# A change to a kernel

A Trainium2 kernel in raw Bass. Each change is traced through the code before it is run; then its result is given, and at the end why.

## The inputs

From the reference program:

~~~python
kernel_name = 'mk_seq_preln_d2_jaxref_r4_a28b4e'
~~~

The reference program's inputs, by name, type and shape:

~~~text
L0_attn_x: float32 [8, 512, 256]
L0_attn_Wqkv: float32 [768, 256]
L0_attn_bqkv: float32 [768]
L0_attn_Wproj: float32 [256, 256]
L0_attn_bproj: float32 [256]
L0_ffn_gate_w: float32 [256, 8]
L0_ffn_w1: float32 [8, 256, 1024]
L0_ffn_b1: float32 [8, 1024]
L0_ffn_w2: float32 [8, 1024, 256]
L0_ffn_b2: float32 [8, 256]
L1_attn_W_Q: float32 [16, 256, 1]
L1_attn_W_K: float32 [16, 256, 1]
L1_attn_W_V: float32 [16, 256, 64]
L1_attn_W_O: float32 [256, 64, 16]
L1_attn_ln1_w: float32 [256]
L1_attn_ln1_b: float32 [256]
L1_attn_ln2_w: float32 [256]
L1_attn_ln2_b: float32 [256]
L1_attn_W1: float32 [256, 1024]
L1_attn_b1: float32 [1024]
L1_attn_W2: float32 [1024, 256]
L1_attn_b2: float32 [256]
L1_ffn_router_w: float32 [256, 64]
L1_ffn_router_b: float32 [64]
L1_ffn_w1: float32 [64, 256, 64]
L1_ffn_b1: float32 [64, 64]
L1_ffn_w2: float32 [64, 64, 256]
L1_ffn_b2: float32 [64, 256]
L1_ffn_sw1: float32 [2, 256, 512]
L1_ffn_sb1: float32 [2, 512]
L1_ffn_sw2: float32 [2, 512, 256]
L1_ffn_sb2: float32 [2, 256]
~~~

## The kernel

This version passes the check below. Parts that the changes do not touch are left out, as marked.

~~~python
from contextlib import ExitStack
import numpy as np
import concourse.bass as bass
from concourse import mybir
F32 = mybir.dt.float32
F32R = mybir.dt.float32r
BF16 = mybir.dt.bfloat16
I32 = mybir.dt.int32
U32 = mybir.dt.uint32
ALU = mybir.AluOpType
ACT = mybir.ActivationFunctionType
AX = mybir.AxisListType
P = 128
B, S, D = 8, 512, 256
TOKENS = B * S
NT = TOKENS // P
TB = S // P
KC = D // P
# ... lines 19 to 25 left out
        self.sem = ctx.enter_context(nc.semaphore(name))
        self.name, self.per_turn, self.base, self.n = name, per_turn, base, 0
    def tick(self, amount=1):
        self.n += amount
        return amount
    def at(self, count, turn=None):
        return (0 if turn is None else turn * self.per_turn) + (self.base + count)
# ... lines 33 to 53 left out
        def sb(name, shape, dt=F32):
            return ctx.enter_context(nc.sbuf_tensor("a0_" + name, shape, dt))
        def ps(name, shape=(P, 512), dt=F32):
            return ctx.enter_context(nc.psum_tensor("a0_" + name, list(shape), dt))
        def sig(name, per_turn=0):
            return Signal(ctx, nc, "a0_" + name, per_turn)
# ... lines 60 to 70 left out
        stats, mv = sb("stats", [P, NT, 6]), sb("mv", [P, NT, 2])
        var, rstd, newton, half, ones = (sb(n_, [P, NT]) for n_ in ("var", "rstd", "newton", "half", "ones"))
# ... lines 73 to 75 left out
        turned = sb("turned", [P, 2, H0, DH0])
# ... lines 77 to 96 left out
        ring = [ps(f"ring{k}", (P, 2 * S)) for k in range(3)]
# ... lines 98 to 125 left out
        loaded, w_split = sig("loaded"), sig("w_split")
        stat_step, refined = sig("stat_step"), sig("refined")
# ... lines 128 to 143 left out
        def turns(engine, prepare, body, finish):
            prepare()
            body(0, 0, False, True)
            with engine.Fori(0, (B - 2) // 2) as i:
                body(i * 2 + 1, 1, True, True)
                body(i * 2 + 2, 0, True, True)
            body(B - 1, 1, True, False)
            finish()
# ... lines 152 to 193 left out
                    sp.dma_start(const_raw[rows, 0, u, :], t["ident"][cut, :]).then_inc(loaded.sem, loaded.tick(16))
# ... lines 195 to 218 left out
            def body(s, m, before, more):
                if more:
                    add_bias(s + 1)
                    stack(s + 1, 1 - m, range(TB))
                    turn_step.close()
# ... lines 224 to 546 left out
def route0_phase(nc, g, t):
    with ExitStack() as ctx:
        def sb(name, shape, dt=F32):
            return ctx.enter_context(nc.sbuf_tensor("r0_" + name, shape, dt))
        def sig(name, per_turn=0, base=0):
            return Signal(ctx, nc, "r0_" + name, per_turn, base)
        gate_raw = sb("gate_raw", [P, KC, E0])
        gate_hi, gate_lo = sb("gate_hi", [P, KC, E0], F32R), sb("gate_lo", [P, KC, E0], F32R)
        tri_raw, tri, ones = sb("tri_raw", [P, P]), sb("tri", [P, P], BF16), sb("ones", [P, P], BF16)
        expert_ids, slot_ids = sb("expert_ids", [P, NT, E0]), sb("slot_ids", [1, MAPPED, E0])
        stats, mv = sb("stats", [P, NT, 6]), sb("mv", [P, NT, 2])
# ... lines 558 to 566 left out
        first = sb("first", [P, NT])
        both = [sb(f"both{k}", [P, NT, E0], BF16) for k in range(3)]
# ... lines 569 to 571 left out
        row_f, over = sb("row_f", [P, NT]), sb("over", [1, MAPPED])
# ... lines 573 to 576 left out
        loaded, split = sig("loaded"), sig("split")
        mean_var, rstd_ready, stat_step = sig("mean_var"), sig("rstd_ready"), sig("stat_step")
# ... lines 579 to 581 left out
        route_step, picked, ranked, rows_ready = sig("route_step"), sig("picked"), sig("ranked"), sig("rows_ready")
# ... lines 583 to 793 left out
def experts0_phase(nc, g, t):
    with ExitStack() as ctx:
        def sb(name, shape, dt=F32):
            return ctx.enter_context(nc.sbuf_tensor("e0_" + name, shape, dt))
        def sig(name, per_turn=0, base=0):
            return Signal(ctx, nc, "e0_" + name, per_turn, base)
        w1, w2 = sb("w1", [P, KC, F0]), sb("w2", [P, FC0, D])
        w1_parts = [[sb(f"w1_{part}{k}", [P, KC, F0], F32R) for part in ("hi", "lo")] for k in range(2)]
        w2_parts = [[sb(f"w2_{part}{k}", [P, FC0, D], F32R) for part in ("hi", "lo")] for k in range(2)]
        b1, b2 = [sb(f"b1_{k}", [P, FC0]) for k in range(2)], [sb(f"b2_{k}", [P, D]) for k in range(2)]
# ... lines 804 to 809 left out
        h_ps = ctx.enter_context(nc.psum_tensor("e0_h_ps", [P, FC0 * SLOT_TOKENS], F32))
# ... lines 811 to 926 left out
        def _(act):
# ... lines 928 to 931 left out
            with act.Fori(0, TURNS) as i:
                for k in range(2):
                    act.wait_ge(rest_loaded[k].sem, rest_loaded[k].at(48 * k, i))
                    for b in range(BANKS):
                        act.wait_ge(h_done.sem, h_done.at(k * BANKS + b + 1, i))
                        act.wait_ge(h_lo.sem, h_lo.at((k - 1) * BANKS + b + 1, i))
                        for f in range(PER_BANK * b, PER_BANK * (b + 1)):
                            at = f * SLOT_TOKENS
                            act.activation(h[:, f, :], h_ps[:, at:at + SLOT_TOKENS], ACT.Gelu,
                                           bias=b1[k][:, f:f + 1]).then_inc(h_ready.sem, h_ready.tick())
# ... lines 942 to 986 left out
HC = HD1 // P
F1 = 1024
FC1 = F1 // P
COS_EPS = 1e-6
def attention1_phase(nc, g, t):
    with ExitStack() as ctx:
        def sb(name, shape, dt=F32):
            return ctx.enter_context(nc.sbuf_tensor("a1_" + name, shape, dt))
        def ps(name):
            return ctx.enter_context(nc.psum_tensor("a1_" + name, [P, S], F32))
        def sig(name, per_turn=0, base=0):
            return Signal(ctx, nc, "a1_" + name, per_turn, base)
        QUAD = 32
        ROWS = QUAD + H1
        parts = lambda name, shape: [sb(f"{name}_{part}", shape, F32R) for part in ("hi", "lo")]
        wqk, wv, wo = parts("wqk", [P, KC, 2, ROWS]), parts("wv", [P, KC, HD1]), parts("wo", [P, HC, D])
        w1, w2 = parts("w1", [P, KC, F1]), parts("w2", [P, FC1, D])
        scale1, shift1, scale2, shift2 = (sb(n_, [P, KC]) for n_ in ("scale1", "shift1", "scale2", "shift2"))
# ... lines 1005 to 1011 stand in the diff
        nothing, two_rows = sb("nothing", [P, P], F32R), sb("two_rows", [P, P], F32R)
        b2_raw, b2_rows = sb("b2_raw", [1, D]), sb("b2_rows", [P, 2, D], F32R)
        stats, mv = sb("stats", [P, NT, 6]), sb("mv", [P, NT, 2])
# ... lines 1015 to 1020 left out
        zn = sb("zn", [P, TB, D])
        yT = sb("yT", [P, KC, S])
        front_T = [parts(f"frontT{m}", [P, KC, S]) for m in range(2)]
        back_T = parts("backT", [P, KC, S])
# ... lines 1025 to 1036 stand in the diff
        loaded, piece_hi, split = sig("loaded"), sig("piece_hi"), sig("split")
        staged = [sig(f"staged{k}") for k in range(3)]
# ... lines 1039 to 1047 stand in the diff
                3), sig("refined2", 12)
        x_plus = sig("x_plus", TB)
        znB, trB, yB_full, yB_hi, yB_lo = sig("znB", TB), sig("trB", KC), sig("yB_full", KC), sig("yB_hi", KC), sig("yB_lo", KC)
        up_done, hid_ready, hid_hi, hid_lo, down_done = (sig(n_, FC1) for n_ in ("up_done", "hid_ready", "hid_hi", "hid_lo",
                "down_done"))
        added = sig("added", TB, 1)
        block = ctx.enter_context(nc.Block())
# ... lines 1055 to 1072 stand in the diff
                (scale1[:, :], t["ln1_w"][:, :]), (shift1[:, :], t["ln1_b"][:, :]),
                (scale2[:, :], t["ln2_w"][:, :]), (shift2[:, :], t["ln2_b"][:, :]),
                (b1[:, :], t["b1_1"][:, :]), (b2_raw[:, :], t["b2_1"].unsqueeze(0)),
                (both[:, :], t["both"][:, :]), (phase[:, :], t["phase"][:, :]),
            ):
                sp.dma_start(dst, src).then_inc(loaded.sem, loaded.tick(16))
# ... lines 1079 to 1083 left out
            def store_rows(s, m):
                sp.wait_ge(rows_ready.sem, rows_ready.at(1, s))
                for j in range(2):
                    rows = slice(j * QUAD, j * QUAD + H1)
                    sp.dma_start(rows_store[m, j], trig[rows, 1, :]).then_inc(rows_stored.sem, rows_stored.tick(16))
                    sp.dma_start(rows_store[m, 2 + j], den[rows, :]).then_inc(rows_stored.sem, rows_stored.tick(16))
                sp.wait_ge(rows_stored.sem, rows_stored.at(64, s))
            def spread_rows(s, m, c):
                k = c % RINGS
                for e in range(2):
                    row = rows_store[m, :, 2 * c + e, :].unsqueeze(0).broadcast_to([DH1, 4, S])
                    sp.dma_start(spread[k][e * DH1:(e + 1) * DH1, :, :], row).then_inc(spread_landed[k].sem, 16)
            def store_tokens(s):
# ... lines 1097 to 1123 stand in the diff
                if n >= RING:
                    pool.wait_ge(combined.sem, combined.at(2 * (n - RING + 1)))
                for k in range(2):
                    pool.indirect_dma_start(
                        out=got(n, k), out_offset=None, in_=t["sorted_y"][:, :],
                        in_offset=bass.IndirectOffsetOnAxis(ap=g.row[k][:, n:n + 1],
# ... lines 1130 to 1132 left out
            def refine(s):
                pool.wait_ge(seeded2.sem, seeded2.at(3, s))
                refined2.n = 0
                rsqrt_refine(pool, refined2, s, rstd2[:, :], half2[:, :], newton2[:, :], three_halves[:, 0, 0:TB])
            def residual(s):
                for n in range(TB):
# ... lines 1139 to 1172 stand in the diff
            dve.memset(b2_rows[:, :, :].bitcast(F32), 0.0).then_inc(stat_step.sem, stat_step.tick())
            dve.memset(two_rows[:, :].bitcast(F32), 0.0).then_inc(stat_step.sem, stat_step.tick())
            dve.wait_ge(stat_step.sem, stat_step.at(stat_step.n))
            for k in range(2):
                dve.memset(two_rows[k * QUAD:k * QUAD + 1, :].bitcast(F32), 1.0).then_inc(stat_step.sem, stat_step.tick())
            def low_weights(pieces):
                for m in pieces:
                    _, _, c, n = BIG[m]
                    dve.wait_ge(piece_hi.sem, piece_hi.at(m + 1))
                    dve.tensor_tensor(part_of(m, 1), raw(m, c, n), part_of(m, 0), ALU.subtract).then_inc(split.sem, split.tick())
# ... lines 1183 to 1205 left out
            for k in range(2):
                dve.tensor_tensor(b2_rows[QUAD:QUAD + 1, k, :], b2_raw[:, :], b2_rows[0:1, 0, :],
                                  ALU.subtract).then_inc(stat_step.sem, stat_step.tick())
            dve.wait_ge(stat_step.sem, stat_step.at(stat_step.n))
            dve.wait_ge(refined.sem, refined.at(12))
            dve.tensor_tensor(minus[:, :], mv[:, :, 0], rstd[:, :], ALU.mult).then_inc(stat_step.sem, stat_step.tick())
            dve.wait_ge(stat_step.sem, stat_step.at(stat_step.n))
            dve.tensor_scalar(minus[:, :], minus[:, :], -1.0, None, ALU.mult).then_inc(stat_step.sem, stat_step.tick())
            dve.wait_ge(stat_step.sem, stat_step.at(stat_step.n))
            token = lambda ap, s, n: ap[:, bass.ds(s * TB + n, 1)]
# ... lines 1216 to 1222 stand in the diff
                    c = int(at[3])
                    dve.wait_ge(yF_hi.sem, yF_hi.at(c + 1, s))
                    dve.tensor_tensor(front_T[m][1][:, c, :], yT[:, c, :], front_T[m][0][:, c, :],
                                      ALU.subtract).then_inc(yF_lo.sem, yF_lo.tick())
                if at == "keys":
                    dve.wait_ge(trig_ready.sem, trig_ready.at(1, s))
                    dve.tensor_tensor_scan(run[0:ROWS, :], ones[0:ROWS, :].broadcast_to([ROWS, S]), trig[:, 1, :], 0.0,
                                           ALU.mult, ALU.add).then_inc(front_step.sem, front_step.tick())
                    dve.wait_ge(front_step.sem, front_step.at(1, s))
# ... lines 1232 to 1243 stand in the diff
                    back_step.n = seeded2.n = 0
                    dve.wait_ge(wo_done.sem, wo_done.at(HC, s))
                    for n in range(TB):
                        dve.scalar_tensor_tensor(out=mixed[:, n, :], in0=g.x[:, s * TB + n, :], scalar=token(rstd, s, n),
                                                 in1=tile_of(wo_ps, n),
                                                 op0=ALU.mult, op1=ALU.add).then_inc(mixed_ready.sem, mixed_ready.tick())
                    for n in range(TB):
                        dve.wait_ge(mixed_ready.sem, mixed_ready.at(n + 1, s))
# ... lines 1252 to 1266 left out
                if at == "low":
                    for c in range(KC):
                        dve.wait_ge(yB_hi.sem, yB_hi.at(c + 1, s))
                        dve.tensor_tensor(back_T[1][:, c, :], yT[:, c, :], back_T[0][:, c, :],
                                          ALU.subtract).then_inc(yB_lo.sem, yB_lo.tick())
                if at == "add":
                    dve.wait_ge(down_done.sem, down_done.at(FC1, s))
                    dve.wait_ge(x_plus.sem, x_plus.at(TB, s))
                    for n in range(TB):
# ... lines 1276 to 1320 stand in the diff
                act.wait_ge(staged[m % 3].sem, staged[m % 3].at(16 * (m // 3 + 1)))
                act.activation(part_of(m, 0), raw(m, c, n), ACT.Copy).then_inc(piece_hi.sem, piece_hi.tick())
            act.wait_ge(split.sem, split.at(len(BIG)))
            def channels(s, c, ps_, done, full, high, dst, scale, shift):
                act.wait_ge(done.sem, done.at(c + 1, s))
                act.activation(yT[:, c, :], ps_[:, :], ACT.Identity, bias=shift[:, c:c + 1],
                               scale=scale[:, c:c + 1]).then_inc(full.sem, full.tick())
                act.wait_ge(full.sem, full.at(c + 1, s))
# ... lines 1329 to 1389 stand in the diff
            TERMS = ((0, 0), (0, 1), (1, 0))
            def product(out, pairs):
                ops = [(l[a], r[b]) for l, r in pairs for a, b in TERMS]
                for m, (l, r) in enumerate(ops):
                    last = pe.matmul(out, l, r, start=(m == 0), stop=(m == len(ops) - 1))
                return last
            def tiles_product(banks, left, right, c, chunks, opening):
                for bank in banks if c == 0 else ():
                    pe.matmul(bank[:, :], opening[:, :], b2_rows[:, :, :].rearrange("p k d -> p (k d)"), start=True, stop=False)
                for n in range(TB):
                    for m, (a, b) in enumerate(TERMS):
# ... lines 1401 to 1494 stand in the diff
CH = ROUTED + SHARED
FAR = -3.0e38
def experts1_phase(nc, g, t, out):
    with ExitStack() as ctx:
        def sb(name, shape, dt=F32):
            return ctx.enter_context(nc.sbuf_tensor("e1_" + name, shape, dt))
        def ps(name):
            return ctx.enter_context(nc.psum_tensor("e1_" + name, [P, 512], F32))
        def sig(name, per_turn=0, base=0):
            return Signal(ctx, nc, "e1_" + name, per_turn, base)
        parts = lambda name, shape: [sb(f"{name}_{part}", shape, F32R) for part in ("hi", "lo")]
        w1, w2 = parts("w1", [P, KC, CH * P]), parts("w2", [P, CH, D])
        BIASES = E1 + 2
        b2 = sb("b2", [P, D])
        b1 = sb("b1", [P, CH])
        router, router_b = sb("router", [P, KC, E1]), sb("router_b", [P, E1])
        SPREADS = 3
        spread = [sb(f"spread{k}", [P, S]) for k in range(SPREADS)]
        top8 = sb("top8", [P, TB, TOPK1])
        stats, mv = top8[:, :, 0:6], sb("mv", [P, TB, 2])
# ... lines 1515 to 1525 left out
        share_store = nc.dram_tensor("share_store", [E1, S], F32, kind="Internal").ap()
# ... lines 1527 to 1529 left out
        h_ps = [ps("h0_ps"), ps("h1_ps")]
# ... lines 1531 to 1541 left out
        spread_landed = [sig(f"spread_landed{k}", 32 * len(range(k, ROUTED, SPREADS))) for k in range(SPREADS)]
        y_hi, y_lo = sig("y_hi", KC), sig("y_lo", KC)
        up_done, h_ready = sig("up_done", CH), sig("h_ready", CH)
        scaled = sig("scaled", ROUTED)
        h_hi, h_lo, down_done = sig("h_hi", CH), sig("h_lo", CH), sig("down_done", CH - 1)
        y_done, added = sig("y_done", TB), sig("added", TB, 1)
# ... lines 1548 to 1550 left out
        STAGES = [stage_buf[:, :], x_res[:, :, :].rearrange("p a b -> p (a b)")]
        flat = lambda tile: tile[:, :, :].rearrange("p a b -> p (a b)")
        PIECES = []
# ... lines 1554 to 1562 left out
        def turns(engine, prepare, body):
            prepare(0, None)
            body(0, True, True)
            with engine.Fori(0, B - 2) as i:
                body(i + 1, True, False)
            body(B - 1, False, False)
# ... lines 1569 to 1631 left out
            def refine(i):
                pool.wait_ge(prep.sem, prep.at(SEEDED, i))
                refined.n = 0
                rsqrt_refine(pool, refined, i, rstd[:, :], half[:, :], newton[:, :], g.three_halves[:, :])
            def body(i, more, first):
                if more:
                    refine(i + 1)
# ... lines 1639 to 1814 left out
                def up(c):
                    if first and c % 8 == 0:
                        pe.wait_ge(w_ready.sem, w_ready.at(AHEAD + GROUP * (c // 8) + 2))
                    if c >= 2:
                        pe.wait_ge(h_ready.sem, h_ready.at(c - 1, i))
                    ops = [(w1[a][:, k, c * P:(c + 1) * P], yT[b][:, k, :]) for k in range(KC) for a, b in TERMS]
                    for m, (l, r) in enumerate(ops):
                        last = pe.matmul(h_ps[c % 2][:, :], l, r, start=(m == 0), stop=(m == len(ops) - 1))
                    last.then_inc(up_done.sem, up_done.tick())
# ... lines 1824 to 1854 left out
        g.ident = ctx.enter_context(nc.sbuf_tensor("ident_f32", [P, P], F32))
        g.three_halves = ctx.enter_context(nc.sbuf_tensor("three_halves", [P, TB], F32))
        g.scratch = ctx.enter_context(nc.sbuf_tensor("scratch", [P, 16], F32))
        t["x3"] = nc.dram_tensor("x3", [B, P, TB, D], F32, kind="Internal").ap()
# ... lines 1859 to 1881 left out
    angles = (pos[:, None] / np.float32(10000.0) ** (np.arange(0, DH0, 2,
                                                               dtype=np.float32) / np.float32(DH0))).astype(np.float32)
# ... lines 1884 to 1903 left out
    out["both"] = np.tile(np.eye(32, 48, dtype=np.float32) + np.eye(32, 48, 32, dtype=np.float32), (4, 1))
# ... lines 1905 to 1931 left out
    for name, value in layouts({k: _np.asarray(v_) for k, v_ in inputs.items()}).items():
# ... lines 1933 to 1937 left out
~~~

## The check

Each version is built for the chip and then run in the instruction-level simulator with its race detector on. The run must end, and the outputs must be finite and agree with the reference within bounds. A version can fail by a data race, a semaphore race, a deadlock, NaN or inf, wrong values, a read of memory that it has not written, or a refusal by the build. The simulator fills memory that was never written with NaN and refuses most reads of bytes that still belong to an earlier tile.

## Change 1, to the kernel above

~~~diff
--- before.py
+++ after.py
@@ -1005,7 +1005,7 @@
         b1 = sb("b1", [P, FC1])
         phase = sb("phase", [P, 1])
         both = sb("both", [P, ROWS])
-        ones, carrier = sb("ones", [P, 1]), sb("carrier", [P, 1])
+        ones, floor = sb("ones", [P, 1]), sb("floor", [P, 1])
         RINGS = 2
         spread = [sb(f"spread{k}", [P, 4, S]) for k in range(RINGS)]
         rows_store = nc.dram_tensor("rows_store", [2, 4, H1, S], F32, kind="Internal").ap()
@@ -1025,12 +1025,13 @@
         trig = sb("trig", [ROWS, 2, S])
         run, den = sb("run", [P, S]), sb("den", [ROWS, S])
         values_heads, running_hidden = sb("values_heads", [P, 4, S]), sb("running_hidden", [P, 4, S])
-        values, heads = ([values_heads[:, k + m, :] for m in range(2)] for k in (0, 2))
-        running, hidden = ([running_hidden[:, k + m, :] for m in range(2)] for k in (0, 2))
+        heads = [values_heads[:, 2 + m, :] for m in range(2)]
+        zf = values_heads[:, 0:2, :].rearrange("p a (b d) -> p (a b) d", d=D)
+        hidden = [running_hidden[:, 2 + m, :] for m in range(2)]
         weighted = sb("weighted", [P, 2, 2, S])
         head_parts = sb("head_parts", [P, 2, 2, S], F32R)
         hidden_parts = sb("hidden_parts", [P, 2, 2, S], F32R)
-        v_ps, f_ps, h_ps = [ps("v0_ps"), ps("v1_ps")], ps("f_ps"), ps("h_ps")
+        v_ps, run_ps, h_ps = [ps("v0_ps"), ps("v1_ps")], ps("run_ps"), ps("h_ps")
         wo_ps = [ps("wo0_ps"), ps("wo1_ps")]
         out_ps = [ps("out0_ps"), ps("out1_ps")]
         tile_of = lambda banks, n: banks[n // 2][:, (n % 2) * D:(n % 2 + 1) * D]
@@ -1039,9 +1040,10 @@
         stat_step, seeded, refined = sig("stat_step"), sig("seeded"), sig("refined")
         znF, trF, yF_full, yF_hi, yF_lo = sig("znF", TB), sig("trF", KC), sig("yF_full", KC), sig("yF_hi", KC), sig("yF_lo", KC)
         angles, tanhs, trig_ready = sig("angles", 2), sig("tanhs", 2), sig("trig_ready", 1)
-        front_step, den_in, den_done, rows_ready = sig("front_step", 3), sig("den_in", 1), sig("den_done", 1), sig("rows_ready", 1)
+        front_step, den_in, den_done, den_taken, rows_ready = sig("front_step", 2), sig("den_in", 1), sig("den_done", 1), sig(
+                "den_taken", 1), sig("rows_ready", 1)
         rows_stored, spread_landed = sig("rows_stored", 64), [sig(f"spread_landed{k}", 16 * HC) for k in range(RINGS)]
-        v_done, v_taken = sig("v_done", HC), sig("v_taken", HC)
+        v_done = sig("v_done", HC)
         weighted_ready, scanned, turned = sig("weighted_ready", 2 * HC), sig("scanned", 2 * HC), sig("turned", 2 * HC)
         heads_ready, heads_hi, heads_lo, wo_done = (sig(n_, HC) for n_ in ("heads_ready", "heads_hi", "heads_lo", "wo_done"))
         mixed_ready, back_step, seeded2, refined2 = sig("mixed_ready", TB), sig("back_step", 2 * TB + 2), sig("seeded2",
@@ -1055,18 +1057,15 @@
         RING = TB
         got = lambda n, k: (zn, mixed)[k][:, n % RING, :]
         gathered, combined = [sig(f"gathered{m}") for m in range(RING)], sig("combined")
-        UPS = {2: (0,), 3: (1,), 4: (2, 3), 5: (4,), 6: (5, 6), 7: (7,)}
         RAW = [weighted[:, :, :, :].rearrange("p a b s -> p (a b s)")] + [tile[:, :,
                                                                                :].rearrange("p a s -> p (a s)") for tile in (values_heads, running_hidden)]
         raw = lambda m, c, n: RAW[m % 3][:, 0:c * n].rearrange("p (c n) -> p c n", c=c)
         BIG = ((wqk, "wqk", KC, 2 * ROWS), (wv, "wv", KC, HD1), (wo, "wo", HC, D),
                (w1, "w1_1", KC, F1), (w2, "w2_1", FC1, D))
         part_of = lambda m, k: BIG[m][0][k][:, :, :, :].rearrange("p c q r -> p c (q r)") if BIG[m][0] is wqk else BIG[m][0][k][:, :, :]
-        def turns(engine, front, body, tail):
-            front()
-            for s in range(B):
-                body(s, s % 2, s > 0, s < B - 1)
-            tail()
+        CHUNKS, BACK = B * HC, HC + 4
+        STAGES = CHUNKS + BACK + 2
+        live = lambda s: 0 <= s < B
         @block.sync
         def _(sp):
             for dst, src in (
@@ -1097,27 +1096,20 @@
                 sp.wait_ge(added.sem, added.at(TB, s))
                 sp.dma_start(t["x3"][s:s + 1, :, :, :].rearrange("o p n d -> p (o n) d"),
                              g.x[:, s * TB:(s + 1) * TB, :]).then_inc(loaded.sem, loaded.tick(16))
-            def first():
-                store_rows(0, 0)
-                for c in range(RINGS):
-                    spread_rows(0, 0, c)
-            def body(s, m, more_back, more_front):
-                for c in range(HC):
-                    if c == 2 and s >= 2:
-                        store_tokens(s - 2)
-                    if c + RINGS == HC and more_front:
-                        store_rows(s + 1, 1 - m)
-                    if c + RINGS < HC or more_front:
-                        sp.wait_ge(turned.sem, turned.at(2 * (c + 1), s))
-                    if c + RINGS < HC:
-                        spread_rows(s, m, c + RINGS)
-                    elif more_front:
-                        spread_rows(s + 1, 1 - m, c + RINGS - HC)
-            def tail():
-                for s in (B - 2, B - 1):
-                    store_tokens(s)
-                sp.wait_ge(loaded.sem, loaded.at(loaded.n))
-            turns(sp, first, body, tail)
+            store_rows(0, 0)
+            for c in range(RINGS):
+                spread_rows(0, 0, c)
+            for n in range(STAGES):
+                s, c = n // HC, n % HC
+                if c == 6 and live(s + 1):
+                    store_rows(s + 1, (s + 1) % 2)
+                if n + RINGS < CHUNKS:
+                    ahead = n + RINGS
+                    sp.wait_ge(turned.sem, turned.at(2 * (n + 1)))
+                    spread_rows(ahead // HC, ahead // HC % 2, ahead % HC)
+                if c == 5 and live(s - 2):
+                    store_tokens(s - 2)
+            sp.wait_ge(loaded.sem, loaded.at(loaded.n))
         @block.gpsimd
         def _(pool):
             for n in range(NT):
@@ -1139,34 +1131,30 @@
                     pool.wait_ge(mixed_ready.sem, mixed_ready.at(n + 1, s))
                     pool.tensor_tensor(g.x[:, s * TB + n, :], g.x[:, s * TB + n, :], mixed[:, n, :],
                                        ALU.add).then_inc(x_plus.sem, x_plus.tick())
-            def low_hidden(s, c):
-                pool.wait_ge(hid_hi.sem, hid_hi.at(c + 1, s))
-                pool.tensor_tensor(hidden_parts[:, c % 2, 1, :], hidden[c % 2][:, :], hidden_parts[:, c % 2, 0, :],
-                                   ALU.subtract).then_inc(hid_lo.sem, hid_lo.tick())
-            def body(s, m, back, front):
-                for c in range(HC):
-                    for u in UPS.get(c, ()) if back else ():
-                        low_hidden(s - 1, u)
-                    pool.wait_ge(turned.sem, turned.at(2 * (c + 1), s))
-                    if c >= 2:
-                        pool.wait_ge(heads_lo.sem, heads_lo.at(c - 1, s))
-                    pool.tensor_tensor(heads[c % 2][:, :], weighted[:, c % 2, 0, :], weighted[:, c % 2, 1, :],
+            for n in range(STAGES):
+                s, c, done, u = n // HC, n % HC, n - 1, n - BACK
+                if 0 <= u < CHUNKS:
+                    pool.wait_ge(hid_hi.sem, hid_hi.at(u + 1))
+                    pool.tensor_tensor(hidden_parts[:, u % 2, 1, :], hidden[u % 2][:, :], hidden_parts[:, u % 2, 0, :],
+                                       ALU.subtract).then_inc(hid_lo.sem, hid_lo.tick())
+                if c == 2 and live(s - 1):
+                    residual(s - 1)
+                if 0 <= done < CHUNKS:
+                    pool.wait_ge(turned.sem, turned.at(2 * (done + 1)))
+                    if done >= 2:
+                        pool.wait_ge(heads_lo.sem, heads_lo.at(done - 1))
+                    pool.tensor_tensor(heads[done % 2][:, :], weighted[:, done % 2, 0, :], weighted[:, done % 2, 1, :],
                                        ALU.add).then_inc(heads_ready.sem, heads_ready.tick())
-                    pool.wait_ge(heads_hi.sem, heads_hi.at(c + 1, s))
-                    pool.tensor_tensor(head_parts[:, c % 2, 1, :], heads[c % 2][:, :], head_parts[:, c % 2, 0, :],
+                    pool.wait_ge(heads_hi.sem, heads_hi.at(done + 1))
+                    pool.tensor_tensor(head_parts[:, done % 2, 1, :], heads[done % 2][:, :], head_parts[:, done % 2, 0, :],
                                        ALU.subtract).then_inc(heads_lo.sem, heads_lo.tick())
-                    if back and c == 2:
-                        residual(s - 1)
-                refine(s)
-            def tail():
-                residual(B - 1)
-                for c in range(FC1):
-                    low_hidden(B - 1, c)
-            turns(pool, lambda: None, body, tail)
+                if c == 1 and live(s - 1):
+                    refine(s - 1)
         @block.vector
         def _(dve):
             dve.memset(three_halves[:, :, :], 1.5).then_inc(stat_step.sem, stat_step.tick())
             dve.memset(ones[:, :], 1.0).then_inc(stat_step.sem, stat_step.tick())
+            dve.memset(floor[:, :], COS_EPS).then_inc(stat_step.sem, stat_step.tick())
             dve.memset(newton[:, :, :], 0.0).then_inc(added.sem, added.base)
             dve.memset(run[:, :], 0.0).then_inc(stat_step.sem, stat_step.tick())
             dve.memset(nothing[:, :].bitcast(F32), 0.0).then_inc(stat_step.sem, stat_step.tick())
@@ -1216,7 +1204,7 @@
             def front(s, m, at):
                 if at == "norm":
                     for n in range(TB):
-                        dve.tensor_scalar(zn[:, n, :], g.x[:, s * TB + n, :], mv[:, bass.ds(s * TB + n, 1), 0],
+                        dve.tensor_scalar(zf[:, n, :], g.x[:, s * TB + n, :], mv[:, bass.ds(s * TB + n, 1), 0],
                                           token(twice, s, n),
                                           ALU.subtract, ALU.mult).then_inc(znF.sem, znF.tick())
                 if at in ("low0", "low1"):
@@ -1232,12 +1220,9 @@
                     dve.tensor_tensor(run[0:ROWS, :], trig[:, 0, :], run[0:ROWS, :], ALU.mult).then_inc(den_in.sem,
                             den_in.tick())
                 if at == "queries":
-                    dve.wait_ge(den_done.sem, den_done.at(1, s))
-                    dve.tensor_scalar(den[:, :], f_ps[0:ROWS, :], COS_EPS, None, ALU.add).then_inc(front_step.sem,
-                            front_step.tick())
+                    dve.wait_ge(den_taken.sem, den_taken.at(1, s))
+                    dve.reciprocal(den[:, :], den[:, :]).then_inc(front_step.sem, front_step.tick())
                     dve.wait_ge(front_step.sem, front_step.at(2, s))
-                    dve.reciprocal(den[:, :], den[:, :]).then_inc(front_step.sem, front_step.tick())
-                    dve.wait_ge(front_step.sem, front_step.at(3, s))
                     dve.tensor_tensor(den[:, :], trig[:, 0, :], den[:, :], ALU.mult).then_inc(rows_ready.sem, rows_ready.tick())
             def back(s, at):
                 if at == "mix":
@@ -1276,45 +1261,60 @@
                         dve.scalar_tensor_tensor(out=g.x[:, s * TB + n, :], in0=tile_of(out_ps, n),
                                                  scalar=token(minus, s, n), in1=g.x[:, s * TB + n, :],
                                                  op0=ALU.add, op1=ALU.add).then_inc(added.sem, added.tick())
-            FRONT = {1: "norm", 2: "low0", 3: "low1", 5: "keys", 6: "queries"}
-            def body(s, m, more_back, more_front):
-                for c in range(HC):
-                    ring = c % 2
-                    dve.wait_ge(v_taken.sem, v_taken.at(c + 1, s))
-                    dve.wait_ge(spread_landed[ring].sem, spread_landed[ring].at(32 * (c // RINGS + 1), s))
-                    if c >= 2:
-                        dve.wait_ge(heads_ready.sem, heads_ready.at(c - 1, s))
-                    for j in range(2):
-                        dve.tensor_tensor(weighted[:, ring, j, :], values[ring][:, :], spread[ring][:, j, :],
-                                          ALU.mult).then_inc(weighted_ready.sem, weighted_ready.tick())
-                    for j in range(2):
-                        dve.wait_ge(weighted_ready.sem, weighted_ready.at(2 * c + j + 1, s))
-                        dve.tensor_tensor_scan(running[j][:, :], ones[:, :].broadcast_to([P, S]), weighted[:, ring, j, :],
-                                               0.0, ALU.mult, ALU.add).then_inc(scanned.sem, scanned.tick())
-                    for j in range(2):
-                        dve.wait_ge(scanned.sem, scanned.at(2 * c + j + 1, s))
-                        dve.tensor_tensor(weighted[:, ring, j, :], running[j][:, :], spread[ring][:, 2 + j, :],
-                                          ALU.mult).then_inc(turned.sem, turned.tick())
-                    if more_back and c == 0:
-                        back(s - 1, "norm")
-                    if more_back and c == 1:
-                        back(s - 1, "low")
-                    if more_front and c in FRONT:
-                        if more_back and FRONT[c] == "norm":
-                            dve.wait_ge(trB.sem, trB.at(KC, s - 1))
-                        front(s + 1, 1 - m, FRONT[c])
-                if more_back:
-                    dve.wait_ge(x_plus.sem, x_plus.at(TB, s - 1))
-                back(s, "mix")
-                if more_back:
-                    back(s - 1, "add")
-            def first():
-                for at in ("norm", "low0", "low1", "keys", "queries"):
-                    front(0, 0, at)
-            def tail():
-                for at in ("norm", "low", "add"):
-                    back(B - 1, at)
-            turns(dve, first, body, tail)
+            def weigh_keys(n, j):
+                k, out = n % 2, run_ps if j == 0 else v_ps[n % 2]
+                dve.tensor_tensor(out[:, :], v_ps[k][:, :], spread[k][:, j, :],
+                                  ALU.mult).then_inc(weighted_ready.sem, weighted_ready.tick())
+            def sum_up(n, j):
+                row = run_ps if j == 0 else v_ps[n % 2]
+                dve.wait_ge(weighted_ready.sem, weighted_ready.at(2 * n + j + 1))
+                dve.tensor_tensor_scan(row[:, :], ones[:, :].broadcast_to([P, S]), row[:, :], 0.0, ALU.mult,
+                                       ALU.add).then_inc(scanned.sem, scanned.tick())
+            def weigh_queries(n, j):
+                k, row = n % 2, run_ps if j == 0 else v_ps[n % 2]
+                dve.wait_ge(scanned.sem, scanned.at(2 * n + j + 1))
+                if n >= 2:
+                    dve.wait_ge(heads_ready.sem, heads_ready.at(n - 1))
+                dve.tensor_tensor(weighted[:, k, j, :], row[:, :], spread[k][:, 2 + j, :],
+                                  ALU.mult).then_inc(turned.sem, turned.tick())
+            for at in ("norm", "low0", "low1", "keys", "queries"):
+                front(0, 0, at)
+            front(1, 1, "norm")
+            for n in range(STAGES):
+                s, c, m = n // HC, n % HC, (n // HC + 1) % 2
+                if n < CHUNKS:
+                    dve.wait_ge(v_done.sem, v_done.at(n + 1))
+                    dve.wait_ge(spread_landed[n % RINGS].sem, spread_landed[n % RINGS].at(32 * (n // RINGS + 1)))
+                    if n:
+                        dve.wait_ge(turned.sem, turned.at(2 * n - 1))
+                    weigh_keys(n, 0)
+                if 0 < n <= CHUNKS:
+                    weigh_queries(n - 1, 1)
+                if n < CHUNKS:
+                    sum_up(n, 0)
+                    weigh_keys(n, 1)
+                    weigh_queries(n, 0)
+                    sum_up(n, 1)
+                if c == 7 and live(s + 2):
+                    dve.wait_ge(trF.sem, trF.at(KC, s + 1))
+                    front(s + 2, s % 2, "norm")
+                if c == 1 and live(s + 1):
+                    front(s + 1, m, "low0")
+                    front(s + 1, m, "low1")
+                if c == 3 and live(s + 1):
+                    front(s + 1, m, "keys")
+                if c == 5 and live(s + 1):
+                    front(s + 1, m, "queries")
+                if c == 1 and live(s - 1):
+                    if s >= 2:
+                        dve.wait_ge(x_plus.sem, x_plus.at(TB, s - 2))
+                    back(s - 1, "mix")
+                if c == 2 and live(s - 1):
+                    back(s - 1, "norm")
+                if c == 3 and live(s - 1):
+                    back(s - 1, "low")
+                if c == 4 and live(s - 2):
+                    back(s - 2, "add")
         @block.scalar
         def _(act):
             for m, (w, _, c, n) in enumerate(BIG):
@@ -1329,61 +1329,48 @@
                 act.activation(dst[0][:, c, :], yT[:, c, :], ACT.Copy).then_inc(high.sem, high.tick())
             def front(s, m, at):
                 if at in ("turn0", "turn1"):
-                    channels(s, int(at[4]), f_ps, trF, yF_full, yF_hi, front_T[m], scale1, shift1)
+                    channels(s, int(at[4]), h_ps, trF, yF_full, yF_hi, front_T[m], scale1, shift1)
                 if at == "angles":
                     for q in range(2):
                         act.wait_ge(angles.sem, angles.at(q + 1, s))
-                        act.activation(trig[:, q, :], f_ps[0:ROWS, :], ACT.Tanh).then_inc(tanhs.sem, tanhs.tick())
+                        act.activation(trig[:, q, :], h_ps[0:ROWS, :], ACT.Tanh).then_inc(tanhs.sem, tanhs.tick())
                     act.wait_ge(tanhs.sem, tanhs.at(2, s))
                     act.activation(trig[:, :, :], trig[:, :, :], ACT.Sin, scale=float(np.pi / 4),
                                    bias=phase[0:ROWS, :]).then_inc(trig_ready.sem, trig_ready.tick())
+                if at == "denominator":
+                    act.wait_ge(den_done.sem, den_done.at(1, s))
+                    act.activation(den[:, :], h_ps[0:ROWS, :], ACT.Identity, bias=floor[0:ROWS, :]).then_inc(den_taken.sem,
+                            den_taken.tick())
             def back_channel(s, c):
                 channels(s, c, h_ps, trB, yB_full, yB_hi, back_T, scale2, shift2)
-            def hidden_chunk(s, c):
-                act.wait_ge(up_done.sem, up_done.at(c + 1, s))
-                if c >= 2:
-                    act.wait_ge(hid_lo.sem, hid_lo.at(c - 1, s))
-                act.activation(hidden[c % 2][:, :], h_ps[:, :], ACT.Gelu_apprx_tanh,
-                               bias=b1[:, c:c + 1]).then_inc(hid_ready.sem, hid_ready.tick())
-                act.wait_ge(hid_ready.sem, hid_ready.at(c + 1, s))
-                if c >= 2:
-                    act.wait_ge(down_done.sem, down_done.at(c - 1, s))
-                act.activation(hidden_parts[:, c % 2, 0, :], hidden[c % 2][:, :], ACT.Copy).then_inc(hid_hi.sem, hid_hi.tick())
-            def value_chunk(s, c):
-                act.wait_ge(v_done.sem, v_done.at(c + 1, s))
-                if c >= 2:
-                    act.wait_ge(weighted_ready.sem, weighted_ready.at(2 * (c - 1), s))
-                act.activation(values[c % 2][:, :], v_ps[c % 2][:, :], ACT.Copy).then_inc(v_taken.sem, v_taken.tick())
-            FRONT = {1: "turn0", 2: "turn1", 4: "angles"}
-            def body(s, m, more_back, more_front):
-                value_chunk(s, 0)
-                for c in range(HC):
-                    if more_back and c == 1:
-                        back_channel(s - 1, 1)
-                    for u in UPS.get(c, ()) if more_back else ():
-                        hidden_chunk(s - 1, u)
-                    if c + 1 < HC:
-                        value_chunk(s, c + 1)
-                    if more_front and c in FRONT:
-                        if more_back and c == 1:
-                            act.wait_ge(yB_lo.sem, yB_lo.at(KC, s - 1))
-                        front(s + 1, 1 - m, FRONT[c])
-                    act.wait_ge(heads_ready.sem, heads_ready.at(c + 1, s))
-                    if c >= 2:
-                        act.wait_ge(wo_done.sem, wo_done.at(c - 1, s))
-                    act.activation(head_parts[:, c % 2, 0, :], heads[c % 2][:, :], ACT.Copy).then_inc(heads_hi.sem,
+            def hidden_chunk(u):
+                act.wait_ge(up_done.sem, up_done.at(u + 1))
+                if u >= 2:
+                    act.wait_ge(hid_lo.sem, hid_lo.at(u - 1))
+                act.activation(hidden[u % 2][:, :], h_ps[:, :], ACT.Gelu_apprx_tanh,
+                               bias=b1[:, u % FC1:u % FC1 + 1]).then_inc(hid_ready.sem, hid_ready.tick())
+                act.wait_ge(hid_ready.sem, hid_ready.at(u + 1))
+                if u >= 2:
+                    act.wait_ge(down_done.sem, down_done.at(u - 1))
+                act.activation(hidden_parts[:, u % 2, 0, :], hidden[u % 2][:, :], ACT.Copy).then_inc(hid_hi.sem, hid_hi.tick())
+            for at in ("turn0", "turn1", "angles", "denominator"):
+                front(0, 0, at)
+            FRONT = {0: "turn0", 1: "turn1", 2: "angles", 4: "denominator"}
+            for n in range(STAGES):
+                s, c, done, u = n // HC, n % HC, n - 1, n - BACK
+                if 0 <= u < CHUNKS:
+                    hidden_chunk(u)
+                if c == 3 and live(s - 1):
+                    back_channel(s - 1, 0)
+                    back_channel(s - 1, 1)
+                if c in FRONT and live(s + 1):
+                    front(s + 1, (s + 1) % 2, FRONT[c])
+                if 0 <= done < CHUNKS:
+                    act.wait_ge(heads_ready.sem, heads_ready.at(done + 1))
+                    if done >= 2:
+                        act.wait_ge(wo_done.sem, wo_done.at(done - 1))
+                    act.activation(head_parts[:, done % 2, 0, :], heads[done % 2][:, :], ACT.Copy).then_inc(heads_hi.sem,
                             heads_hi.tick())
-                    if more_back and c == 0:
-                        back_channel(s - 1, 0)
-            def first():
-                for at in ("turn0", "turn1", "angles"):
-                    front(0, 0, at)
-            def tail():
-                for c in range(KC):
-                    back_channel(B - 1, c)
-                for c in range(FC1):
-                    hidden_chunk(B - 1, c)
-            turns(act, first, body, tail)
         @block.tensor
         def _(pe):
             pe.wait_ge(split.sem, split.at(len(BIG)))
@@ -1401,94 +1388,103 @@
                         last = pe.matmul(tile_of(banks, n), left[:, c % 2, a, n * P:(n + 1) * P], right[b][:, c, :],
                                          start=False, stop=(c == chunks - 1 and m == 2 and n % 2 == 1))
                 return last
-            def turn_tokens(ps_, c):
+            def turn_tokens(src, c):
                 for n in range(TB):
-                    last = pe.transpose(ps_[:, n * P:(n + 1) * P], zn[:, n, c * P:(c + 1) * P], g.ident[:, :])
+                    last = pe.transpose(h_ps[:, n * P:(n + 1) * P], src[:, n, c * P:(c + 1) * P], g.ident[:, :])
                 return last
-            def value(s, m, c):
-                if c >= 2:
-                    pe.wait_ge(v_taken.sem, v_taken.at(c - 1, s))
-                elif s:
-                    pe.wait_ge(v_taken.sem, v_taken.at(HC - 1 + c, s - 1))
-                product(v_ps[c % 2][:, :], [([w[:, k, c * P:(c + 1) * P] for w in wv],
-                                      [y[:, k, :] for y in front_T[m]]) for k in range(KC)]).then_inc(v_done.sem, v_done.tick())
-            def front(s, m, at):
-                if at == "turn0":
-                    pe.wait_ge(znF.sem, znF.at(TB, s))
-                    if s:
-                        pe.wait_ge(front_step.sem, front_step.at(2, s - 1))
-                    turn_tokens(f_ps, 0).then_inc(trF.sem, trF.tick())
-                if at == "turn1":
-                    pe.wait_ge(yF_full.sem, yF_full.at(1, s))
-                    turn_tokens(f_ps, 1).then_inc(trF.sem, trF.tick())
-                if at == "angles":
-                    pe.wait_ge(yF_lo.sem, yF_lo.at(KC, s))
-                    for q in range(2):
-                        if q:
-                            pe.wait_ge(tanhs.sem, tanhs.at(1, s))
-                        product(f_ps[0:ROWS, :], [([w[:, k, q, :] for w in wqk],
-                                                   [y[:, k, :] for y in front_T[m]]) for k in range(KC)]).then_inc(angles.sem, angles.tick())
-                if at == "denominator":
-                    pe.wait_ge(den_in.sem, den_in.at(1, s))
-                    pe.matmul(f_ps[0:ROWS, :], both[:, :], run[:, :], start=True, stop=True).then_inc(den_done.sem,
-                            den_done.tick())
-            def back_turn(s, c):
-                if c == 0:
-                    pe.wait_ge(znB.sem, znB.at(TB, s))
+            def value(n):
+                s, c = n // HC, n % HC
+                if n >= 2:
+                    pe.wait_ge(turned.sem, turned.at(2 * (n - 1)))
+                product(v_ps[n % 2][:, :], [([w[:, k, c * P:(c + 1) * P] for w in wv],
+                                             [y[:, k, :] for y in front_T[s % 2]]) for k in range(KC)]).then_inc(v_done.sem,
+                        v_done.tick())
+            def turn_front(s, c):
+                pe.wait_ge(znF.sem, znF.at(TB, s))
+                turn_tokens(zf, c).then_inc(trF.sem, trF.tick())
+            def turn_back(s, c):
+                pe.wait_ge(znB.sem, znB.at(TB, s))
+                if c:
+                    pe.wait_ge(yB_full.sem, yB_full.at(c, s))
+                turn_tokens(zn, c).then_inc(trB.sem, trB.tick())
+            def find_angles(s):
+                pe.wait_ge(yF_lo.sem, yF_lo.at(KC, s))
+                for q in range(2):
+                    if q:
+                        pe.wait_ge(tanhs.sem, tanhs.at(2 * s + 1))
+                    product(h_ps[0:ROWS, :], [([w[:, k, q, :] for w in wqk],
+                                               [y[:, k, :] for y in front_T[s % 2]]) for k in range(KC)]).then_inc(angles.sem,
+                            angles.tick())
+            def denominator(s):
+                pe.wait_ge(den_in.sem, den_in.at(1, s))
+                pe.matmul(h_ps[0:ROWS, :], both[:, :], run[:, :], start=True, stop=True).then_inc(den_done.sem,
+                        den_done.tick())
+            def up(u):
+                if u % FC1 == 0:
+                    pe.wait_ge(yB_lo.sem, yB_lo.at(KC, u // FC1))
                 else:
-                    pe.wait_ge(yB_full.sem, yB_full.at(c, s))
-                turn_tokens(h_ps, c).then_inc(trB.sem, trB.tick())
-            def up(s, c):
-                if c == 0:
-                    pe.wait_ge(yB_lo.sem, yB_lo.at(KC, s))
-                else:
-                    pe.wait_ge(hid_ready.sem, hid_ready.at(c, s))
+                    pe.wait_ge(hid_ready.sem, hid_ready.at(u))
+                c = u % FC1
                 product(h_ps[:, :], [([w[:, k, c * P:(c + 1) * P] for w in w1],
                                       [y[:, k, :] for y in back_T]) for k in range(KC)]).then_inc(up_done.sem, up_done.tick())
-            def down(s, c):
-                if c == 0:
-                    pe.wait_ge(added.sem, added.at(0, s))
-                pe.wait_ge(hid_lo.sem, hid_lo.at(c + 1, s))
-                tiles_product(out_ps, hidden_parts, w2, c, FC1, two_rows).then_inc(down_done.sem, down_done.tick())
-            def weigh(s, c):
-                pe.wait_ge(heads_lo.sem, heads_lo.at(c + 1, s))
-                tiles_product(wo_ps, head_parts, wo, c, HC, nothing).then_inc(wo_done.sem, wo_done.tick())
-            FRONT = {1: "turn0", 2: "turn1", 4: "angles", 5: "denominator"}
-            def body(s, m, more_back, more_front):
-                for c in range(HC):
-                    if c + 1 < HC:
-                        value(s, m, c + 1)
-                    if more_back and c == 1:
-                        back_turn(s - 1, 1)
-                    if more_back:
-                        for u in UPS.get(c, ()):
-                            up(s - 1, u)
-                            if u:
-                                down(s - 1, u - 1)
-                    if c:
-                        weigh(s, c - 1)
-                    if more_back and c == 0:
-                        back_turn(s - 1, 0)
-                    if more_front and c in FRONT:
-                        front(s + 1, 1 - m, FRONT[c])
-                if more_front:
-                    value(s + 1, 1 - m, 0)
-                if more_back:
-                    down(s - 1, FC1 - 1)
-                weigh(s, HC - 1)
-            def first():
-                for at in ("turn0", "turn1", "angles", "denominator"):
-                    front(0, 0, at)
-                value(0, 0, 0)
-            def tail():
-                for c in range(KC):
-                    back_turn(B - 1, c)
-                for c in range(FC1):
-                    up(B - 1, c)
-                    if c:
-                        down(B - 1, c - 1)
-                down(B - 1, FC1 - 1)
-            turns(pe, first, body, tail)
+            def down(u):
+                if u % FC1 == 0:
+                    pe.wait_ge(added.sem, added.at(0, u // FC1))
+                pe.wait_ge(hid_lo.sem, hid_lo.at(u + 1))
+                tiles_product(out_ps, hidden_parts, w2, u % FC1, FC1, two_rows).then_inc(down_done.sem, down_done.tick())
+            def weigh(n):
+                if n % HC == 0 and n:
+                    pe.wait_ge(mixed_ready.sem, mixed_ready.at(TB, n // HC - 1))
+                pe.wait_ge(heads_lo.sem, heads_lo.at(n + 1))
+                tiles_product(wo_ps, head_parts, wo, n % HC, HC, nothing).then_inc(wo_done.sem, wo_done.tick())
+            turn_front(0, 0)
+            pe.wait_ge(yF_full.sem, yF_full.at(1, 0))
+            turn_front(0, 1)
+            find_angles(0)
+            pe.wait_ge(tanhs.sem, tanhs.at(2, 0))
+            denominator(0)
+            value(0)
+            for n in range(STAGES):
+                s, c, u = n // HC, n % HC, n - BACK
+                if n + 1 < CHUNKS:
+                    value(n + 1)
+                if 0 <= u < CHUNKS:
+                    if live(s + 1) and c == 1:
+                        pe.wait_ge(yF_full.sem, yF_full.at(1, s + 1))
+                    if live(s + 1) and c == 2:
+                        pe.wait_ge(yF_full.sem, yF_full.at(2, s + 1))
+                    if live(s + 1) and c == 3:
+                        pe.wait_ge(tanhs.sem, tanhs.at(2, s + 1))
+                    if live(s + 1) and c == 5:
+                        pe.wait_ge(den_taken.sem, den_taken.at(1, s + 1))
+                    up(u)
+                if live(s + 1) and c in (0, 1, 2, 4):
+                    if 0 <= u < CHUNKS:
+                        pe.wait_ge(hid_ready.sem, hid_ready.at(u + 1))
+                    if c == 0:
+                        if s == 0:
+                            pe.wait_ge(den_taken.sem, den_taken.at(1, 0))
+                        turn_front(s + 1, 0)
+                    if c == 1:
+                        pe.wait_ge(yF_full.sem, yF_full.at(1, s + 1))
+                        turn_front(s + 1, 1)
+                    if c == 2:
+                        pe.wait_ge(yF_full.sem, yF_full.at(2, s + 1))
+                        find_angles(s + 1)
+                    if c == 4:
+                        pe.wait_ge(tanhs.sem, tanhs.at(2, s + 1))
+                        denominator(s + 1)
+                if live(s - 1) and c == 3:
+                    if live(s + 1):
+                        pe.wait_ge(tanhs.sem, tanhs.at(2, s + 1))
+                    if 0 <= u < CHUNKS:
+                        pe.wait_ge(hid_ready.sem, hid_ready.at(u + 1))
+                    turn_back(s - 1, 0)
+                    turn_back(s - 1, 1)
+                if 0 <= u - 1 < CHUNKS:
+                    down(u - 1)
+                if 0 <= n - 2 < CHUNKS:
+                    weigh(n - 2)
 E1, TOPK1, F1E = 64, 8, 64
 ROUTED = E1 * F1E // P
 SHARED = 2 * 512 // P
~~~

### Trace

1. Hunks in order.
 - `carrier` becomes `floor`, the same [P, 1].
 - `values`/`running` go; `zf` views `values_heads[:, 0:2]`; bank `f_ps` becomes `run_ps`.
 - `front_step` per turn 3→2; `den_taken` is new; `v_taken` is gone.
 - `turns`/`UPS` are replaced by `CHUNKS`, `BACK`, `STAGES`.
 - SP: stage loop over `spread`, `rows_store`, stores.
 - Pool: loop with `done = n - 1`, `u = n - BACK`.
 - DVE: `floor` memset, norm into `zf`, key/scan/query work in `run_ps` and `v_ps`.
 - ACT: front, back and hidden all read `h_ps`; ACT now writes `den`.
 - PE: the front and back transposes, the angles, the denominator and `up` all go to `h_ps`; new waits.

2. Constants. The four-token tiles give TB=4, D=256, KC=2; FC1=8. The old UPS and `c == 7` fit HC=8. So CHUNKS=64, BACK=12, STAGES=78, and n=77 is s=9, c=5. PSUM holds v0, v1, run, h, wo0, wo1, out0, out1: eight 2 KiB banks, as before. SBUF does not grow.

3. Is `zf` legal and free? Slice [P,2,512] splits into b=2, d=256 and merges to [P,4,256]. `values_heads` is also staging RAW[1], last for m=4. `low_weights` waits `piece_hi.at(m + 1)` after ACT's read and itself reads on DVE, which waits `stat_step.at(stat_step.n)` on its own later work before it writes `zf`. No call to it can follow `def front`, as those lines are printed. `heads` sits in 2:4, disjoint. Prefix `front(1, 1, "norm")` follows "queries" of token 0, which waits `den_taken`, behind both `trF` transposes. Later norms wait `trF.at(KC, s + 1)`. Closed.

4. `floor`: the memset ticks `stat_step` and DVE waits for `stat_step.n` before the front. ACT reads it after `den_done`, which needs DVE's later `den_in`. A 48-row bias at partition 0 matches `h_ps[0:ROWS]` and `den`. Closed.

5. DVE operands. `weigh_keys` has one PSUM input (`v_ps`) and SBUF `spread`; the scan has SBUF `ones` and a PSUM row; `weigh_queries` has one PSUM row. The Trainium skill's PSUM page allows at most one PSUM tensor input and wants 4-byte writes; all are F32. The in-place operations read and write each element at the same place.

6. DVE counts. n=0: keys(0,0) weighted_ready 1; sum_up waits 1, scanned 1; keys(0,1) gives 2; queries(0,0) waits scanned 1, turned 1; sum_up(0,1) waits 2, scanned 2. n=1: waits turned `2*1-1`=1, so `run_ps` is free; queries(0,1) waits scanned 2, turned 2. n=40: waits turned 79, which is queries(39,0); queries(39,1) waits scanned 80 and makes turned 80. n=64: only queries(63,1), turned 128. keys(n,1) overwrites `v_ps` after sum_up(n,0) waited for keys(n,0), its other reader. `weighted` is guarded by `heads_ready.at(n - 1)`.

7. Can PE overwrite `v_ps` early, with `v_taken` gone? value(2) waits turned 2; value(41) waits turned 80, chunk 39 complete; value(63) waits 124, chunk 61. SP refills the spread ring for n+2 after turned 2(n+1). `spread_landed` is 32 per chunk per ring: chunk 40 waits 32*21, two DMAs each. Closed.

8. `h_ps` has five users. Steady s, PE order:
 - c=0: up waits `hid_ready(u)`, then `hid_ready(u+1)` before turn_front(s+1,0).
 - c=1: `yF_full` 1 before up, `hid_ready` before the second turn.
 - c=2: `yF_full` 2, up, `hid_ready`, find_angles; q=1 waits `tanhs.at(2 * s + 1)`.
 - c=3: tanhs 2, up, `hid_ready`, turn_back 0, `yB_full` 1, turn_back 1.
 - c=4: u%8=0 waits `yB_lo`, behind both channel reads; then `hid_ready` before denominator.
 - c=5: `den_taken` before up.
 Each ACT read is covered.

9. Suspicion: at n=8 (s=1, c=0, u=-4) turn_front(2,0) waits neither `hid_ready` nor `den_taken`, whose wait stands under `s == 0`. Does ACT's read of denominator(1) race it? DVE "queries" at n=5 waits `den_taken.at(1, 1)`. At n=8 PE first issues value(9), waiting turned 16, made by DVE in stage 8 after that wait. The order holds through DVE. n=0 has the explicit wait; n=9 to 11 use `yF_full` and tanhs; n=12 is u=0 and waits `yB_lo.at(KC, 0)`.

10. `yT` and parts. back_channel at c=3 needs `trB`, behind find_angles' wait for `yF_lo`, so the front lows have read `yT`. The next turn0 comes after hidden chunks whose `up` at c=4 waited `yB_lo`. `back_T[0]` is rewritten after `trB`, behind up(u%8=7) at c=3; the tensor page says matmuls complete in program order. The same covers `front_T`: value(8s-1) precedes `trF` of s+1.

11. `trig`, `den`, rows. SP's store_rows(s) waits `rows_stored` before any spread of chunk 8s; DVE waits for that spread at 8s before making `yF_lo` of s+1, which find_angles and then ACT's tanh need. ACT's `den` write is later still. `front_step`: scan 1, reciprocal 2 per token, waits 1 and 2. `run` is rewritten after `den_taken`. Closed.

12. Deadlock trace, middle token. DVE c=1: lows need ACT turn1, fed by PE c=1, whose value needs turned already made in that DVE stage. Mix waits wo_done(8,s-1) from weigh(8s-1), PE stage 8s+1, fed by pool stage 8s. weigh(8s) at c=2 waits mixed_ready, made at c=1. Pool refine at c=1 feeds DVE norm at c=2. Low at c=3 needs ACT c=3 and PE turn_back c=3, fed by norm. Keys c=3, denominator c=4, queries c=5, rows c=6 in SP descend. Add(s-2) at c=4 needs down at PE stage 8s+4, fed by pool stage 8s+3. The first down of s-1 at c=5 waits `added` from c=4. No cycle.

13. Pool and ends. `heads_lo.at(done - 1)`, `wo_done.at(done - 1)`, `down_done.at(u - 1)` each name chunk minus 2. `mixed` waits x_plus(s-2). Final: turn_back(7) n=67, up(63) n=75, down(63) n=76, add(7) n=76, store_tokens(7) n=77 of 78.

14. Forecast: no fault found. The riskiest new access is turn_front(2,0) into `h_ps` at n=8, closed by "queries" waiting `den_taken` and `value` waiting `turned`. Uses of the removed names in left-out lines cannot be judged. The version should pass.

Verdict before the run: it passes the check (chance of passing: 85 in 100).

### Result

The version passed the check. It also gave the right result on a Trainium2 chip.

## Why change 1 passed

A near version failed with a data race:

~~~text
RaceCondition: Single-core race (core 0)
WRITE(x3) without proper synchronization with prior op WRITE(x3) that updates a1_loaded to 256, but this WRITE only waited on a1_loaded >= 208. Both are SDMA packets (numbered per (queue, engine) ring, over the whole run, in the order their producers registered them): prior is packets on HWDGE queue of SP (qSPDynamicHW) engines 0,1,2,3,4,5,6,7,8,9,10,11,12,13,14,15 (#409 on engine 0); current is packets on HWDGE queue of SP (qSPDynamicHW) engines 0,1,2,3,4,5,6,7,8,9,10,11,12,13,14,15 (#410 on engine 0): same ring (engine 0), but no packet from #409 up to (not including) #410 carries DMB or WB, [cut]
[cut]
~~~

From that version to this one:

~~~diff
--- before.py
+++ after.py
@@ -1110,5 +1110,4 @@
                 if c == 5 and live(s - 2):
                     store_tokens(s - 2)
-            store_tokens(B - 1)
             sp.wait_ge(loaded.sem, loaded.at(loaded.n))
         @block.gpsimd
~~~

The easiest place to break the new SP loop is the end of the token stores. The old `tail` stored tokens B-2 and B-1 after its loop. In the new one `if c == 5 and live(s - 2): store_tokens(s - 2)` must cover every token exactly once.

STAGES is 64 + 12 + 2 = 78, so s reaches 9. c == 5 with s from 2 to 9 stores tokens 0 to 7, the last at n=77. By then `added.at(TB, s)` for token 7 has its source, `back(7, "add")` at n=76.

The near version kept `store_tokens(B - 1)` after the loop, so token 7 was written to `x3` twice. The printed list loads eight tensors, 128 on `loaded`, and eight stores bring it to 256. That matches the message: the prior WRITE(x3) updates `a1_loaded` to 256 and the next packet, #410, writes `x3` again. Nothing waits on that completion between them. Where its 208 comes from is not printed.

The deciding rule, in the message and in the Trainium skill's DMA page, is that two DMAs that write the same bytes are not ordered by sharing a ring; a wait on the first one's full semaphore count before the second is issued orders them. Without the extra line each `x3` slice has one writer in this phase, and the final `loaded` wait covers all eight.

The trace in hindsight. The forecast was right. Step 13 decided it on the near version's point: it puts add(7) at n=76 and store_tokens(7) at n=77 of 78, though it did not say that each token is stored only once. Steps 6 to 9 close the other large risk, the shared PSUM banks; turned 79 at n=40, turned 80 for value(41) and turned 16 for value(9) recount correctly. One reason is overstated: step 3 says that the lines after `def front` are printed, but lines 1252 to 1266, inside `back`, are left out, so it could not exclude a call of `low_weights` there from the print. Step 2 took HC=8 from the old tables, since `HD1` is left out; the passing run is consistent with both.

To carry over. When a loop with a separate tail is turned into one staged loop, enumerate which stage issues each store and check that no leftover tail call writes the same DRAM slice again without a wait on the first store's completion.
